# A change to a kernel

A Trainium2 kernel in raw Bass. Each change is traced through the code before it is run; then its result is given, and at the end why.

## The inputs

The reference program's inputs, by name, type and shape:

~~~text
L0_attn_hidden: float32 [8, 1024, 128]
L0_attn_w_norm_in: float32 [128]
L0_attn_w_in_proj: float32 [128, 1544]
L0_attn_conv_w: float32 [256, 1, 4]
L0_attn_conv_b: float32 [256]
L0_attn_w_dt: float32 [8, 256]
L0_attn_b_dt: float32 [256]
L0_attn_A_log: float32 [8]
L0_attn_D: float32 [8]
L0_attn_w_norm_out: float32 [256]
L0_attn_w_out_proj: float32 [256, 128]
L0_ffn_Wg: float32 [128, 8]
L0_ffn_W1: float32 [8, 128, 256]
L0_ffn_b1: float32 [8, 256]
L0_ffn_W2: float32 [8, 256, 128]
L0_ffn_b2: float32 [8, 128]
~~~

## The kernel

This version passes the check below. Parts that the changes do not touch are left out, as marked.

~~~python
from contextlib import ExitStack
import numpy as np
import concourse.bass as bass
from concourse import mybir
ALU = mybir.AluOpType
ACT = mybir.ActivationFunctionType
F32 = mybir.dt.float32
F32R = mybir.dt.float32r
BF16 = mybir.dt.bfloat16
AX = mybir.AxisListType.X
P = 128
BATCH, SEQ, D = 8, 1024, 128
TOK = BATCH * SEQ
TILES = TOK // P
TG = 4
GT = TG * P
GROUPS = TOK // GT
GB = SEQ // GT
DI, NH, HD, NS, KC = 256, 8, 32, 64, 4
# ... lines 20 to 22 left out
NB = DI // P
# ... lines 24 to 30 left out
NE, FH = 8, 256
FB = FH // P
PARTS = 2
HROWS = 32
MASKED = -1e30
ROW = D + 4
C_TOK, C_RANK, C_BIAS, C_SCALE = D, D + 1, D + 2, D + 3
BLK = 2 * P
BUCKET = TOK + BLK
NBLK = 2 * TOK // BLK + NE - 1
class Signal:
    def __init__(self, nc, name, per):
        self.sem, self.per = nc.alloc_semaphore(name), per
    def of(self, idx, k=None):
        return idx * self.per + (self.per if k is None else k)
# ... lines 46 to 52 left out
def route_plan():
    steps = ("turn", "logits", "stats", "norm", "first", "second", "places", "index", "scatter")
    plan = {s: {} for s in steps}
    def put(step, q, *when):
        for gi in when:
            plan[step].setdefault(gi, []).append(q)
    end = (GROUPS, 0)
    for q in range(GROUPS):
        g = q + 2
        if q < GROUPS - 4:
            for step, when in zip(steps, ((g, 1), (g, 2), (g, 3), (g + 1, 0), (g + 1, 0), (g + 1, 1), (g + 1, 2),
                                          (g + 1, 2))):
                put(step, q, when)
            for i in range(TG):
                put("scatter", (q, i), (g + 2, i))
        elif q == GROUPS - 4:
# ... lines 69 to 75 stand in the diff
            for i in range(TG):
                put("scatter", (q, i), end)
        else:
            for step in steps[:-1]:
                put(step, q, end)
            for i in range(TG):
                put("scatter", (q, i), end)
    return plan
def build(nc, hidden, w_norm_in, w_in, conv_w, conv_b, w_dt, b_dt, a_log, d_skip, w_norm_out, w_out,
          wg, w1, b1, w2, b2, out):
    xall = nc.alloc_sbuf_tensor("xall", [P, TILES, ROW], F32)
    buckets = nc.dram_tensor("expert_rows", (NE * BUCKET + BLK, ROW), F32).ap()
    returned = nc.dram_tensor("expert_results", (2 * TOK, D), F32).ap()
    banks = [nc.alloc_psum_tensor(f"bank{i}", [P, 512], F32) for i in range(8)]
    with ExitStack() as front_buffers:
        att = attention(nc, front_buffers, xall, banks, hidden, w_norm_in, w_in, conv_w, conv_b, w_dt, b_dt, a_log,
                        d_skip, w_norm_out, w_out, wg, buckets)
    with ExitStack() as expert_buffers:
        moe = experts(nc, expert_buffers, xall, banks, att, buckets, returned, w1, b1, w2, b2, out)
        with nc.Block() as block:
            @block.sync
            def _(sp):
                att.sync(sp)
# ... lines 99 to 119 left out
def col(i, w=P):
    return slice(i * w, (i + 1) * w)
def attention(nc, buffers, xall, banks, hidden, w_norm_in, w_in, conv_w, conv_b, w_dt, b_dt, a_log,
# ... lines 123 to 125 left out
    def sb(name, shape, dt=F32):
        return buffers.enter_context(nc.sbuf_tensor(name, shape, dt))
    def sig(name, per=1):
        return Signal(nc, name, per)
    PE, DVE, SE, PL = nc.tensor, nc.vector, nc.scalar, nc.gpsimd
    ident = keep("ident", [P, P])
# ... lines 132 to 199 left out
    thi = sb("thi", [P, GT], F32R)
    tlo = sb("tlo", [P, GT], F32R)
# ... lines 202 to 226 left out
    prep = sig("dve_weights_prepared", 1)
# ... lines 228 to 234 left out
    thi_ready = sig("thi_ready")
    tlo_ready = sig("tlo_ready")
# ... lines 237 to 271 left out
    mg_ready = sig("scores_decayed", 2)
# ... lines 273 to 286 left out
    ROUTE = 16
    route = sig("route_steps", ROUTE)
# ... lines 289 to 332 left out
        def __init__(self, g, f, before, seq=None):
# ... lines 334 to 345 left out
    def load_all(sp):
# ... lines 347 to 350 left out
        sp.dma_start(xall[:, 0:TG, 0:D], v[:, 0:TG, :]).then_inc(loaded0, 16)
# ... lines 352 to 354 left out
        sp.dma_start(xall[:, TG:first, 0:D], v[:, TG:first, :]).then_inc(loaded_second, 16)
# ... lines 356 to 368 left out
        sp.dma_start(xall[:, first:TILES, 0:D], v[:, first:TILES, :]).then_inc(loaded1, 16)
# ... lines 370 to 372 left out
    def pool_identity(pl):
        PL.memset(neghalf2[:], -0.5).then_inc(const_step.sem, 1)
        PL.memset(ident[:], 0.0).then_inc(const_step.sem, 1)
# ... lines 376 to 427 left out
    PREP_PROJ = 5
    PREP = PREP_PROJ + NB + 1
    def dve_prepare(dve):
        dve.wait_ge(w_loaded, W_LOADS)
        DVE.tensor_scalar(wf[:, 0:O_DT], wraw[:, 0:O_DT], wn_in[:, 0:1], None, ALU.mult).then_inc(prep.sem, 1)
        dve.wait_ge(prep_pe.sem, 1)
        DVE.tensor_copy(wdt_in_t, banks[7][0:NH, 0:P]).then_inc(prep.sem, 1)
        dve.wait_ge(prep_act.sem, 1)
        DVE.tensor_tensor(wlo[:, 0:O_DT], wf[:, 0:O_DT], whi[:, 0:O_DT].bitcast(F32), ALU.subtract
                          ).then_inc(prep.sem, 1)
        dve.wait_ge(prep_pe.sem, 2)
        DVE.tensor_scalar(wf[:, O_DT:WCOLS], banks[6][:, 0:DI], wn_in[:, 0:1], None, ALU.mult
                          ).then_inc(prep.sem, 1)
        dve.wait_ge(prep_act.sem, 2)
        DVE.tensor_tensor(wlo[:, O_DT:WCOLS], wf[:, O_DT:WCOLS], whi[:, O_DT:WCOLS].bitcast(F32), ALU.subtract
                          ).then_inc(prep.sem, 1)
    def dve_prepare_small(dve):
        dve.wait_ge(v_loaded, V_LOADS)
        for n in range(NB):
            DVE.tensor_scalar(wo[:, n, :], wo_raw[:, n, :], wn_out[:, n:n + 1], None, ALU.mult
                              ).then_inc(prep.sem, 1)
    def dve_prepare_hsum(dve):
        dve.wait_ge(const_step.sem, CONSTS)
        dve.wait_ge(prep_act.sem, 3)
        DVE.tensor_tensor(hsum[:, :, 0:NH], hmask[:],
                          alog[:].rearrange("p (o h) -> p o h", o=1).to_broadcast([P, NB, NH]), ALU.mult
                          ).then_inc(prep.sem, 1)
    def pe_prepare(pe):
        pe.wait_ge(const_step.sem, CONST_IDENT)
        pe.wait_ge(w_loaded, W_LOADS)
        PE.transpose(banks[7][0:NH, 0:P], wraw[:, O_DT:PROJ], ident[:]).then_inc(prep_pe.sem, 1)
        pe.wait_ge(prep.sem, 2)
        PE.matmul(banks[6][:, 0:DI], wdt_in_t, wdt_rows, start=True, stop=True).then_inc(prep_pe.sem, 1)
    def act_prepare(act):
        act.wait_ge(prep.sem, 1)
        SE.activation(whi[:, 0:O_DT], wf[:, 0:O_DT], ACT.Copy).then_inc(prep_act.sem, 1)
        act.wait_ge(loaded0, 16)
        act_h(act, 0, 0, static)
        act.wait_ge(prep.sem, 4)
        SE.activation(whi[:, O_DT:WCOLS], wf[:, O_DT:WCOLS], ACT.Copy).then_inc(prep_act.sem, 1)
        act.wait_ge(v_loaded, V_LOADS)
        SE.activation(alog[:], alog[:], ACT.Exp).then_inc(prep_act.sem, 1)
# ... lines 470 to 498 left out
    def act_h(act, f, par, dyn):
        act.wait_ge(coef_step.sem, coef_step.of(f))
        if due(f - 1):
            act.wait_ge(fr_done.sem, fr_done.of(f - 1, 1))
        for i in range(TG):
            x = xall[:, f * TG + i, 0:D]
            SE.activation(h[:, i, :], x, ACT.Identity, scale=lnt[:, 0, i:i + 1], bias=lnt[:, 4, i:i + 1]
                          ).then_inc(h_ready.sem, 1)
    def pe_front(pe, f, par, fr, key):
        bank = fr.bank(key)
        fr.free(pe, key)
        if key == "h":
            pe.wait_ge(h_ready.sem, h_ready.of(f))
            for i in range(TG):
                mm = PE.transpose(bank[:, col(i)], h[:, i, :], ident[:])
        elif key == "a":
            if isinstance(f, int) and f == 0:
                pe.wait_ge(prep.sem, PREP)
# ... lines 517 to 519 left out
            for k, term in enumerate((dtv, dta)):
                for n in range(NB):
                    for i in range(TG):
                        mm = PE.matmul(bank[i * HROWS:(i + 1) * HROWS, 0:P], hsum[:, n, :], term[:, n, col(i)],
                                       start=k + n == 0, stop=k + n == NB, skip_group_check=True)
        else:
            if key == "x0":
                pe.wait_ge(thi_ready.sem, thi_ready.of(f))
                pe.wait_ge(tlo_ready.sem, tlo_ready.of(f))
                if isinstance(f, int) and f == 0:
                    pe.wait_ge(prep.sem, PREP_PROJ)
# ... lines 531 to 533 left out
            mm = PE.matmul(bank[:], wlo[:, w], thi[:], start=False, stop=True)
# ... lines 535 to 628 left out
    def dve_front(dve, f, par, fr, key, seq=0):
# ... lines 630 to 667 left out
    def pool_history(pl, f, par, first_of_batch):
        if due(f - 2):
            pl.wait_ge(xt_ready.sem, xt_ready.of(f - 2))
        if first_of_batch:
            apart(pl, f)
            PL.memset(xraw[:, par, :, 0:KC - 1], 0.0).then_inc(hist_ready.sem, 1)
        else:
            if due(f - 1):
                pl.wait_ge(xraw_ready.sem, xraw_ready.of(f - 1))
            apart(pl, f)
            PL.tensor_copy(xraw[:, par, :, 0:KC - 1], xraw[:, 1 - par, :, GT:GT + KC - 1]
                           ).then_inc(hist_ready.sem, 1)
# ... lines 680 to 691 left out
    def pe_scores(pe, t, i, g, par):
# ... lines 693 to 698 left out
        for j in range(NP):
            for q in range(2):
                half = slice(q * NS, (q + 1) * NS)
                mm = PE.matmul(banks[4 + q][:, col(j)], bt[par][half, j, col(i)], ct[par][half, j, col(i)],
                               start=True, stop=True, skip_group_check=True)
        mm.then_inc(gg_done.sem, 1)
    def pe_turns(pe, t, i, g, par, fr):
# ... lines 706 to 709 left out
        for n in range(NB):
            mm = PE.transpose(fr.bank("xtr", i)[:, col(n)], xt[par][:, n, c], ident[:])
# ... lines 712 to 714 left out
        for j in range(NP):
            mm = PE.transpose(banks[7][:, col(j)], bt[par][:, j, c], ident[:])
# ... lines 717 to 719 left out
        for n in range(NB):
            PE.matmul(banks[6][:, col(n)], sel_e[:, n, :], parts[:, par, c], start=True, stop=True,
                      skip_group_check=True)
        last = parts[:, par, i * P + P - 1:i * P + P]
        PE.matmul(banks[6][:, DI:DI + NH], last.to_broadcast([P, P]), sel_a[:], start=True, stop=True,
                  skip_group_check=True).then_inc(ee_done.sem, 1)
    def pe_out_tile(pe, t, tp, last=False):
# ... lines 727 to 732 left out
        bank = banks[7]
        for n in range(NB):
            PE.matmul(bank[:, 0:D], y4[:, n, :], wo[:, n, :], start=n == 0, stop=n == NB - 1)
        PE.matmul(bank[:, D:2 * D], ysum[:], ones[:], start=True, stop=True).then_inc(oo_done.sem, 1)
    def pe_y(pe, t, i, g, par, tp, first_tile):
        pe.wait_ge(xtok_ready.sem, xtok_ready.of(t))
        pe.wait_ge(e_ready.sem, e_ready.of(t))
        pe.wait_ge(mg_ready.sem, mg_ready.of(t, 1))
        for slot in range(NH):
            if slot == HH:
                pe.wait_ge(mg_ready.sem, mg_ready.of(t, 2))
# ... lines 744 to 749 left out
        for hd in range(NH):
            q, n = hd % 4, hd // 4
            mm = PE.matmul(banks[6][q * HD:(q + 1) * HD, DI + n * P:DI + (n + 1) * P],
                           state[:, 1 - tp, hd // 2, hd % 2, :], ct[par][:, hd // 2, col(i)],
                           start=True, stop=True, skip_group_check=True)
        mm.then_inc(yy_done.sem, 1)
# ... lines 756 to 759 left out
        for j in range(NP):
            mm = PE.matmul(banks[7][:, col(j, 2 * HD)], btok[:, col(j)], xw[:, col(j, 2 * HD)], start=True,
                           stop=True,
                           skip_group_check=True)
        mm.then_inc(ss_done.sem, 1)
    def act_decays(act, t, tp):
        for hf in range(2):
            act.wait_ge(dd_done.sem, dd_done.of(t, hf + 1))
            if hf == 0 and due(t - 1):
                act.wait_ge(mg_ready.sem, mg_ready.of(t - 1))
# ... lines 770 to 772 left out
    def act_turned(act, t, i, tp, fr):
# ... lines 774 to 777 left out
        SE.activation(xtok[:], fr.bank("xtr", i)[:, 0:DI], ACT.Copy).then_inc(xtok_ready.sem, 1)
# ... lines 779 to 781 left out
        SE.activation(btok[:], banks[7][:], ACT.Copy).then_inc(btok_ready.sem, 1)
# ... lines 783 to 786 left out
        SE.activation(edec[:], banks[6][:, 0:DI + NH], ACT.Exp).then_inc(e_ready.sem, 1)
    def act_square(act, t, tp):
# ... lines 789 to 791 left out
        SE.activation(ysq[:], y4[:], ACT.Square).then_inc(ysq_ready.sem, 1)
    def act_out(act, t, i, par, g):
# ... lines 794 to 797 left out
        SE.activation(og[:, par, i, 0:D + 1], banks[7][:, 0:D + 1], ACT.Copy).then_inc(og_ready.sem, 1)
# ... lines 799 to 825 left out
    def pool_gate(pl, t, i, g, par, tp):
        if i == 0:
            pl.wait_ge(zsig_step.sem, zsig_step.of(g))
        apart(pl, t)
        PL.tensor_tensor(zt[par][:, :, col(i)], zsig[par][:, :, col(i)], zt[par][:, :, col(i)], ALU.mult
                         ).then_inc(zt_ready.sem, 1)
        pl.wait_ge(zt_ready.sem, zt_ready.of(t))
        pl.wait_ge(y_step.sem, y_step.of(t))
        if due(t - 1):
            pl.wait_ge(oo_done.sem, oo_done.of(t - 1))
        apart(pl, t)
        PL.tensor_tensor(y4[:], y1[:], zt[par][:, :, col(i)], ALU.mult).then_inc(y4_ready.sem, 1)
    def dve_scores(dve, t, tp):
        if due(t - 1):
            dve.wait_ge(yy_done.sem, yy_done.of(t - 1))
        for hf in range(2):
# ... lines 842 to 844 left out
            DVE.tensor_tensor(mg[:, heads, :], banks[4 + hf][:].rearrange("p (h l) -> p h l", l=P),
                              m[:, heads, :], ALU.mult).then_inc(mg_ready.sem, 1)
    def dve_y(dve, t, i, par, tp):
# ... lines 848 to 853 left out
        for n in range(NB):
            DVE.scalar_tensor_tensor(out=y2[:, n, :], in0=xt[par][:, n, col(i)], scalar=dcol[:, n:n + 1],
                                     in1=banks[6][:, col(n)], op0=ALU.mult, op1=ALU.add).then_inc(y_step.sem, 1)
        dve.wait_ge(y_step.sem, y_step.of(t, 3))
        DVE.tensor_tensor(y1[:], y1[:], y2[:], ALU.add).then_inc(y_step.sem, 1)
    def dve_state(dve, t, tp, last_of_batch):
        dve.wait_ge(ss_done.sem, ss_done.of(t))
        dve.wait_ge(dec_ready.sem, dec_ready.of(t))
        for q in range(2):
            rows = slice(q * NS, (q + 1) * NS)
            if last_of_batch:
                DVE.memset(state[rows, tp, :, q, :], 0.0).then_inc(state_ready.sem, 1)
# ... lines 866 to 869 left out
    def pool_post1(pl, g, par):
        pl.wait_ge(og_ready.sem, og_ready.of(g * TG + TG - 1))
        apart(pl, g)
        PL.tensor_scalar(pt[:, 0, :], og[:, par, :, D], 1.0 / DI, RMS_EPS, ALU.mult, ALU.add
                         ).then_inc(post_pool1.sem, 1)
        pl.wait_ge(post_pool1.sem, post_pool1.of(g, 1))
        apart(pl, g)
        PL.tensor_tensor(pt[:, 1, :], pt[:, 0, :], neghalf, ALU.pow).then_inc(post_pool1.sem, 1)
# ... lines 878 to 899 left out
    def pool_post2(pl, g):
        pl.wait_ge(post_dve1.sem, post_dve1.of(g))
        apart(pl, g)
        PL.tensor_scalar(pt[:, 2, :], pmv[:, :, 1], LN_EPS, None, ALU.add).then_inc(post_pool2.sem, 1)
        pl.wait_ge(post_pool2.sem, post_pool2.of(g, 1))
        apart(pl, g)
        PL.tensor_tensor(pt[:, 3, :], pt[:, 2, :], neghalf, ALU.pow).then_inc(post_pool2.sem, 1)
# ... lines 907 to 934 left out
    def pool_route_constants(pl):
# ... lines 936 to 943 left out
        PL.iota(counter[:], pattern=[[1, NBLK + 1]], base=0, channel_multiplier=0).then_inc(route_const.sem, 1)
# ... lines 945 to 954 left out
    def pe_wg(pe):
        pe.wait_ge(v_loaded, V_LOADS)
        pe.wait_ge(cleared.sem, 1)
        PE.matmul(banks[5][:, 0:NE], ones[:], wg[:], start=True, stop=True).then_inc(prep_wg.sem, 1)
    def dve_wg(dve):
        dve.wait_ge(prep_wg.sem, 1)
        DVE.scalar_tensor_tensor(out=wgc[:], in0=banks[5][:, 0:NE], scalar=-1.0 / D, in1=wg[:], op0=ALU.mult,
                                 op1=ALU.add).then_inc(prep_wg.sem, 1)
    def pe_route_turn(pe, q, fr):
        pe.wait_ge(x2_ready.sem, x2_ready.of(q))
        fr.free(pe, "turn", q)
        for i in range(TG):
            mm = PE.transpose(fr.bank("turn", q)[:, col(i)], xall[:, q * TG + i, 0:D], ident[:])
        mm.then_inc(x2_turned.sem, 1)
    def act_route_turn(act, q, fr):
# ... lines 970 to 972 left out
        SE.activation(x2t, fr.bank("turn", q)[:], ACT.Copy).then_inc(x2t_ready.sem, 1)
    def pe_route_logits(pe, q, fr):
        pe.wait_ge(x2t_ready.sem, x2t_ready.of(q))
        fr.free(pe, "logits", q)
        for i in range(TG):
            mm = PE.matmul(fr.bank("logits", q)[:, i * NE:(i + 1) * NE], x2t[:, col(i)], wgc[:], start=True,
                           stop=True, skip_group_check=True)
        mm.then_inc(lg_done.sem, 1)
    def act_route_logits(act, q):
        act.wait_ge(lg_done.sem, lg_done.of(q))
        if due(q - 1):
            act.wait_ge(route.sem, route.of(q - 1, 6))
        SE.activation(lg[:].rearrange("p t e -> p (t e)"), route_bank["logits", q][:, 0:TG * NE], ACT.Copy
                      ).then_inc(lg_held.sem, 1)
    def pe_route_places(pe, q, fr):
        pe.wait_ge(route.sem, route.of(q, 14))
# ... lines 989 to 992 left out
        PE.matmul(out_, ones16[0:1, :], base16[0:1, :, :], start=False, stop=True).then_inc(pos_done.sem, 1)
    def dve_route_stats(dve, q):
# ... lines 995 to 997 left out
        for i in range(TG):
            DVE.bn_stats(xst6[:, i, :], xall[:, q * TG + i, 0:D]).then_inc(xstats.sem, 1)
# ... lines 1000 to 1002 left out
    def pool_route_norm(pl, q):
# ... lines 1004 to 1007 left out
        PL.tensor_tensor(xall[:, group(q), C_SCALE], xln[:, 0, :], neghalf, ALU.pow).then_inc(xcoef.sem, 1)
# ... lines 1009 to 1011 left out
    def dve_route_first(dve, q):
        top, rank1 = mtop[:, 0, group(q)], xall[:, group(q), C_RANK:C_RANK + 1]
        dve.wait_ge(lg_held.sem, lg_held.of(q))
        if due(q - 1):
            dve.wait_ge(route.sem, route.of(q - 1))
        else:
            dve.wait_ge(route_const.sem, ROUTE_CONSTS)
        DVE.tensor_reduce(top, lg[:], AX, ALU.max).then_inc(route.sem, 1)
        dve.wait_ge(route.sem, route.of(q, 1))
        DVE.tensor_tensor(hit[:], lg[:], wide(top), ALU.is_equal).then_inc(route.sem, 1)
        dve.wait_ge(route.sem, route.of(q, 2))
        DVE.tensor_tensor(hit[:], hit[:], ranks, ALU.mult).then_inc(route.sem, 1)
        dve.wait_ge(route.sem, route.of(q, 3))
        DVE.tensor_reduce(xall[:, group(q), C_RANK], hit[:], AX, ALU.max).then_inc(route.sem, 1)
        dve.wait_ge(route.sem, route.of(q, 4))
        DVE.tensor_tensor(chosen[:, 0], ranks, rank1.to_broadcast([P, TG, NE]), ALU.is_equal).then_inc(route.sem, 1)
        dve.wait_ge(route.sem, route.of(q, 5))
        DVE.scalar_tensor_tensor(out=left[:], in0=chosen[:, 0], scalar=MASKED, in1=lg[:], op0=ALU.mult, op1=ALU.add
                                 ).then_inc(route.sem, 1)
    def dve_route_second(dve, q):
        top = mtop[:, 1, group(q)]
        dve.wait_ge(route.sem, route.of(q, 6))
        DVE.tensor_reduce(top, left[:], AX, ALU.max).then_inc(route.sem, 1)
        dve.wait_ge(route.sem, route.of(q, 7))
        DVE.tensor_tensor(hit[:], left[:], wide(top), ALU.is_equal).then_inc(route.sem, 1)
        dve.wait_ge(route.sem, route.of(q, 8))
        DVE.tensor_tensor(hit[:], hit[:], ranks, ALU.mult).then_inc(route.sem, 1)
        dve.wait_ge(route.sem, route.of(q, 9))
        DVE.tensor_reduce(rank2[:], hit[:], AX, ALU.max).then_inc(route.sem, 1)
        dve.wait_ge(route.sem, route.of(q, 10))
        DVE.tensor_tensor(chosen[:, 1], ranks, wide(rank2[:]), ALU.is_equal).then_inc(route.sem, 1)
        if due(q - 1):
            dve.wait_ge(pos_done.sem, pos_done.of(q - 1))
        DVE.tensor_copy(count16[:, :, 0:1], total16[:, :, TG:TG + 1]).then_inc(route.sem, 1)
        dve.wait_ge(route.sem, route.of(q, 11))
        DVE.tensor_tensor(count16[:, :, 1:TG + 1].rearrange("p e t -> p t e"), chosen[:, 0], chosen[:, 1], ALU.add
                          ).then_inc(route.sem, 1)
        dve.wait_ge(route.sem, route.of(q, 13))
        DVE.tensor_tensor_scan(total16[:].rearrange("p e t -> p (e t)"), chain16[:].rearrange("p e t -> p (e t)"),
                               count16[:].rearrange("p e t -> p (e t)"), 0.0, ALU.mult, ALU.add
                               ).then_inc(route.sem, 1)
    def dve_route_index(dve, q):
        at = route_bank["places", q][:, 0:NE * TG].rearrange("p (o e t) -> p o t e", o=1, e=NE)
        dve.wait_ge(pos_done.sem, pos_done.of(q))
        DVE.tensor_tensor(spot[:], chosen[:], at.to_broadcast([P, 2, TG, NE]), ALU.mult).then_inc(route.sem, 1)
        dve.wait_ge(route.sem, route.of(q, 15))
        with nc.allow_low_precision(reason="a sum with one term that is not zero, a whole number"):
            DVE.tensor_reduce(row_index[:, :, group(q)], spot[:], AX, ALU.add).then_inc(route.sem, 1)
    def pool_scatter(pl, q, i):
        t = q * TG + i
        pl.wait_ge(route.sem, route.of(q))
        pl.wait_ge(xcoef.sem, xcoef.of(q))
        for k in range(2):
            PL.indirect_dma_start(buckets, bass.IndirectOffsetOnAxis(row_index[:, k, t:t + 1], 0), xall[:, t, :], None
                                  ).then_inc(scattered, 16)
    SCATTERED = 2 * TILES * 16
    def run(eng, what, b, u, last, moe=None):
        g = b * GB + u
        dyn = static if isinstance(b, int) else dynamic
        par = u
# ... lines 1072 to 1078 left out
        for i in range(TG):
            t, tp = g * TG + i, i % 2
# ... lines 1081 to 1146 left out
    def dve_body(dve, t, i, g, f, par, tp, fr, dyn, norm, moe, seq, end_of_batch, begin, fu):
        has_post = not (isinstance(g, int) and g == 0)
# ... lines 1149 to 1165 left out
        if i == 0 and has_post and not (isinstance(g, int) and g == 1):
            dve_post2(dve, g - 2, dyn)
        if f is not None and i == 1:
            dve_conv(dve, f, fu, range(2, 5))
        if i == 2 and has_post:
            dve_post1(dve, g - 1, 1 - par, dyn)
            dve_post1_stats(dve, g - 1)
        if f is not None and i == 3:
            dve_front(dve, f, fu, fr, "parts", fseq)
            dve_front(dve, f, fu, fr, "zheld")
            dve_front(dve, f, fu, fr, "xt")
# ... lines 1177 to 1179 left out
            dve_route_first(dve, q)
        for q in plan("second", g, i):
            dve_route_second(dve, q)
        for q in plan("index", g, i):
            dve_route_index(dve, q)
        dve_y(dve, t, i, par, tp)
        dve_state(dve, t, tp, end_of_batch)
# ... lines 1187 to 1197 stand in the diff
            pool_post2(pl, g - 1)
        for q in plan("norm", g, i):
# ... lines 1200 to 1205 stand in the diff
        for b in range(1, BATCH - 1):
            for u in range(GB):
                run(eng, body, b, u, False)
        for u in range(GB):
            run(eng, body, BATCH - 1, u, True, moe)
    G_LAST, T_LAST = GROUPS - 1, TILES - 1
    def tensor_program(pe, moe):
# ... lines 1213 to 1222 left out
        pe.wait_ge(prep.sem, PREP)
# ... lines 1224 to 1226 left out
        pe_route_places(pe, GROUPS - 3, fr)
# ... lines 1228 to 1262 left out
    def vector_program(dve, moe):
# ... lines 1264 to 1285 left out
        dve_route_index(dve, GROUPS - 3)
        dve_post2(dve, G_LAST - 1, static)
        dve_post1(dve, G_LAST, 1, static)
        dve_post1_stats(dve, G_LAST)
        dve_route_stats(dve, G_LAST - 1)
        dve_route_first(dve, G_LAST - 1)
        dve_post2(dve, G_LAST, static)
        dve_route_second(dve, G_LAST - 1)
        dve_route_stats(dve, G_LAST)
        dve_route_index(dve, G_LAST - 1)
        dve_route_first(dve, G_LAST)
        dve_route_second(dve, G_LAST)
        dve_route_index(dve, G_LAST)
    def gpsimd_program(pl, moe):
        pool_identity(pl)
        pool_norm(pl, 0, static)
        pool_history(pl, 0, 0, True)
        pool_selectors(pl)
        pool_norm(pl, 1, static)
        pool_clear(pl)
        pool_route_constants(pl)
        pl.wait_ge(cleared.sem, CLEARED)
# ... lines 1308 to 1317 stand in the diff
            for i in range(TG):
                pool_scatter(pl, q, i)
    def row_copies(sp, b, u):
        g = GB * b + u
        sp.wait_ge(part_ready.sem, part_ready.of(g))
        if due(g - 2):
            sp.wait_ge(ee_done.sem, ee_done.of((g - 2) * TG + TG - 1))
        for i in range(TG):
            for k in range(PARTS):
                part = csplit[i * HROWS:i * HROWS + NH, u, k, :].bitcast(F32)
                sp.dma_start(parts[32 * k:32 * k + NH, u, col(i)].bitcast(F32), part
                             ).then_inc(rows_ready[u][i], 16)
                sp.dma_start(rows[u][32 * k + NH:32 * k + NH + 1, :, col(i)].bitcast(F32), part
                             ).then_inc(rows_ready[u][i], 16)
    def sync_program(sp):
# ... lines 1333 to 1343 left out
        sp.wait_ge(fr_done.sem, fr_done.of(G_LAST))
        sp.wait_ge(part_ready.sem, part_ready.of(G_LAST))
        sp.wait_ge(ctd_ready.sem, ctd_ready.of(G_LAST))
        sp.wait_ge(xt_ready.sem, xt_ready.of(G_LAST))
        sp.wait_ge(y4_ready.sem, y4_ready.of(G_LAST * TG - 1))
    this = Part()
    this.ident = ident
# ... lines 1351 to 1357 left out
    this.route = route
# ... lines 1359 to 1361 left out
    this.g_last = G_LAST
    this.t_last = T_LAST
# ... lines 1364 to 1368 left out
    this.mg_ready = mg_ready
# ... lines 1370 to 1376 left out
def experts(nc, buffers, xall, banks, att, rows_d, back_d, w1_d, b1_d, w2_d, b2_d, out):
    def sb(name, shape, dt=F32):
        return buffers.enter_context(nc.sbuf_tensor("moe_" + name, shape, dt))
    def sig(name, per=1):
        return Signal(nc, "moe_" + name, per)
    PE, DVE, SE, PL = nc.tensor, nc.vector, nc.scalar, nc.gpsimd
    I32 = mybir.dt.int32
# ... lines 1384 to 1390 stand in the diff
    b2 = sb("b2", [P, NE, D])
    b1row = sb("b1_rows", [NE * FB, P])
    b1 = sb("b1", [P, NE, FB])
    number = sb("numbers", [P, NBLK + 1])
    rows_of = sb("rows_of", [P, NE])
    over = sb("over", [P, NE, 33])
    blocks_of = sb("blocks_of", [P, NE])
    block_end = sb("block_end", [P, NE])
    past = sb("past", [P, NBLK, NE])
    expert = sb("expert", [P, NBLK])
    first_of = sb("first_of", [P, NBLK])
    place = sb("place", [P, NBLK])
    own_rank = sb("own_rank", [P, NBLK])
    pad_at = sb("pad_at", [P, NE], I32)
# ... lines 1405 to 1415 stand in the diff
    share = sb("share", [P, 4, TILES])
    held = [w1[:].rearrange("p e k h -> p (e k h)").bitcast(F32)[:, n * 2 * GT:(n + 1) * 2 * GT] for n in range(4)]
    held += [w1f[:].rearrange("p e h -> p (e h)")[:, n * 2 * GT:(n + 1) * 2 * GT] for n in range(2)]
    pair = [v.rearrange("p (t k d) -> p t k d", t=TG, k=2) for v in held]
    acc = sb("acc", [P, 2, TG, D])
    st6 = sb("st6", [P, TG, 6])
    mv = sb("mv", [P, TG, 2])
    post = sb("post", [P, 2, 4, TG])
    outb = sb("outb", [P, 3, TG, D])
# ... lines 1425 to 1428 left out
    prep = sig("weights_prepared", 1)
# ... lines 1430 to 1435 left out
    hn_ready = sig("h_ready", NT)
    turned = sig("h_turned")
    thi_ready = sig("t_hi_ready")
    tlo_ready = sig("t_lo_ready")
    w1_ready = sig("w1_picked", 2)
    up_done = sig("up_done", FB)
    hid_ready = sig("hidden_ready", FB)
    down_done = sig("down_done")
    dest_ready = sig("destinations_ready")
    y_ready = sig("y_ready")
    returned = [nc.alloc_semaphore(f"moe_rows_returned{n}") for n in range(BACK)]
# ... lines 1447 to 1454 left out
    def act_prepare(act):
        act.wait_ge(loaded, LOADS)
        SE.activation(w1[:, :, 0, :], w1f[:], ACT.Copy).then_inc(prep_act.sem, 1)
    def dve_prepare(dve):
        dve.wait_ge(prep_act.sem, 1)
        DVE.tensor_tensor(w1[:, :, 1, :], w1f[:], w1[:, :, 0, :].bitcast(F32), ALU.subtract).then_inc(prep.sem, 1)
    def pe_count(pe):
        pe.wait_ge(loaded, LOADS)
        pe.wait_ge(att.route.sem, att.route.of(att.g_last, 14))
        PE.transpose(small_bank[:, 2 * NE:2 * NE + NE * FB], b1row[:], ident[0:NE * FB, 0:NE * FB]
                     ).then_inc(prep_pe.sem, 1)
        PE.matmul(small_bank[:, 0:NE], att.ones16[:], att.total16[:, :, TG], start=True, stop=True,
                  skip_group_check=True).then_inc(counted.sem, 1)
    def dve_table(dve):
# ... lines 1469 to 1473 left out
        DVE.tensor_copy(number[:], att.counter[:]).then_inc(table.sem, 1)
        dve.wait_ge(counted.sem, 1)
        DVE.tensor_copy(rows_of[:], small_bank[:, 0:NE]).then_inc(table.sem, 1)
        dve.wait_ge(table.sem, 2)
        DVE.scalar_tensor_tensor(out=pad_at[:], in0=number[:, 0:NE], scalar=float(BUCKET), in1=rows_of[:],
                                 op0=ALU.mult, op1=ALU.add).then_inc(table.sem, 1)
# ... lines 1480 to 1498 left out
        DVE.tensor_tensor(place[:], numbers, first_of[:], ALU.subtract).then_inc(table.sem, 1)
        DVE.tensor_scalar(own_rank[:], expert[:], -1.0, float(NE), ALU.mult, ALU.add).then_inc(table.sem, 1)
        DVE.tensor_scalar(block_expert[:], expert[:], float(NE - 1), None, ALU.min).then_inc(table.sem, 1)
        dve.wait_ge(table.sem, 11)
        DVE.tensor_scalar(place[:], place[:], float(BLK), None, ALU.mult).then_inc(table.sem, 1)
        dve.wait_ge(table.sem, 14)
        DVE.scalar_tensor_tensor(out=first_of[:], in0=expert[:], scalar=float(BUCKET), in1=place[:], op0=ALU.mult,
                                 op1=ALU.add).then_inc(table.sem, 1)
# ... lines 1507 to 1509 left out
    PREP = 2
    def dve_prepare_b1(dve):
        dve.wait_ge(prep_pe.sem, 1)
        DVE.tensor_copy(b1[:].rearrange("p e n -> p (e n)"), small_bank[:, 2 * NE:2 * NE + NE * FB]
                        ).then_inc(prep.sem, 1)
    def dve_gap(dve):
        dve.wait_ge(att.xcoef.sem, att.xcoef.of(att.g_last))
        DVE.tensor_tensor(share[:, 0, :], att.mtop[:, 1, :], att.mtop[:, 0, :], ALU.subtract
                          ).then_inc(share_step.sem, 1)
        dve.wait_ge(share_step.sem, 1)
        DVE.tensor_tensor(share[:, 0, :], share[:, 0, :], xall[:, :, C_SCALE], ALU.mult).then_inc(share_step.sem, 1)
    def act_share(act):
        act.wait_ge(share_step.sem, 2)
        SE.activation(share[:, 1, :], share[:, 0, :], ACT.Exp).then_inc(share_step.sem, 1)
    def dve_share(dve):
        dve.wait_ge(share_step.sem, 3)
        DVE.tensor_scalar(share[:, 0, :], share[:, 1, :], 1.0, None, ALU.add).then_inc(share_step.sem, 1)
        dve.wait_ge(share_step.sem, 4)
        DVE.reciprocal(share[:, 2, :], share[:, 0, :]).then_inc(share_step.sem, 1)
        dve.wait_ge(share_step.sem, 5)
# ... lines 1530 to 1572 stand in the diff
        if b >= 2:
# ... lines 1574 to 1607 stand in the diff
    def dve_dest(dve, b):
        dve.wait_ge(block_loaded[b % IN], 16 * (b // IN + 1))
        if b >= BACK:
            dve.wait_ge(returned[b % BACK], 16 * NT * (b // BACK))
        v = block_in[:, b % IN, :, :]
# ... lines 1613 to 1623 stand in the diff
        pl.wait_ge(y_ready.sem, y_ready.of(b))
        for n in range(NT):
            PL.indirect_dma_start(back_d, bass.IndirectOffsetOnAxis(dest[:, b % BACK, n:n + 1], 0),
                                  yout[:, b % BACK, n, :], None, bounds_check=2 * TOK - 1, oob_is_err=False
                                  ).then_inc(returned[b % BACK], 16)
    def returns(slot):
        return 16 * NT * len(range(slot, NBLK, BACK))
    def act_scale(act, g):
# ... lines 1632 to 1634 left out
        for i in range(TG):
            t = g * TG + i
            SE.activation(acc[:, g % 2, i, :], pair[g % PAIRS][:, i, 0, :], ACT.Copy, scale=share[:, 2, t:t + 1]
# ... lines 1638 to 1663 left out
    def act_norm(act, g):
# ... lines 1665 to 1668 left out
        for i in range(TG):
            SE.activation(outb[:, g % 3, i, :], acc[:, g % 2, i, :], ACT.Identity, scale=c[:, 2, i:i + 1],
                          bias=c[:, 3, i:i + 1]).then_inc(normed.sem, 1)
# ... lines 1672 to 1675 left out
    def sync_program(sp):
# ... lines 1677 to 1680 left out
        sp.dma_start(b2[:], b2_d.rearrange("(o e) d -> o e d", o=1).to_broadcast([P, NE, D])).then_inc(loaded, 16)
# ... lines 1682 to 1686 left out
        sp.wait_ge(att.spare_rows, 16)
        sp.wait_ge(pads_done, 16 * NE)
        sp.wait_ge(table.sem, TABLED)
        sp.wait_ge(att.scattered, att.scattered_all)
        for b in range(NBLK):
# ... lines 1692 to 1694 left out
            at = sp.value_load(block_at[0:1, b:b + 1], min_val=0, max_val=NE * BUCKET)
            sp.dma_start(block_in[:, b % IN], rows_d[bass.ds(at, BLK), :].rearrange("(n p) c -> p n c", p=P)
                         ).then_inc(block_loaded[b % IN], 16)
        for n in range(BACK):
# ... lines 1699 to 1703 left out
        for o in range(GROUPS):
            g = o + PAIRS - 1
            if g < GROUPS:
                if g >= PAIRS:
                    sp.wait_ge(mixed.sem, mixed.of(g - PAIRS))
                sp.dma_start(pair[g % PAIRS], got[:, g * TG:(g + 1) * TG]).then_inc(pair_loaded[g % PAIRS], 16)
            sp.wait_ge(out_ready.sem, out_ready.of(o))
            sp.dma_start(ov[:, o * TG:(o + 1) * TG, :], outb[:, o % 3]).then_inc(stored[o % 3], 16)
        for n in range(3):
            sp.wait_ge(stored[n], 16 * len(range(n, GROUPS, 3)))
# ... lines 1714 to 1736 stand in the diff
                act_scale(act, g)
            if g:
                act_norm(act, g - 1)
    def vector_program(dve):
        dve_table(dve)
# ... lines 1742 to 1754 stand in the diff
        dve_y(dve, NBLK - 1)
        for g in range(GROUPS + 1):
            if g < GROUPS:
                dve_mix(dve, g)
            if g:
                dve_out(dve, g - 1)
    def gpsimd_program(pl):
        for b in range(NBLK):
            pool_return(pl, b)
        for g in range(GROUPS):
# ... lines 1765 to 1795 left out
~~~

## The check

Each version is built for the chip and then run in the instruction-level simulator with its race detector on. The run must end, and the outputs must be finite and agree with the reference within bounds. A version can fail by a data race, a semaphore race, a deadlock, NaN or inf, wrong values, a read of memory that it has not written, or a refusal by the build. The simulator fills memory that was never written with NaN and refuses most reads of bytes that still belong to an earlier tile. The race detector takes semaphore waits and drains, with what follows from them, as order. Queue order serves between TensorE's matmuls and transposes, except in the row-tile case below; on another engine it does not order a compute instruction's write after an earlier compute instruction's read, whatever the distance. It also counts as data races, when nothing orders them, two engines on one PSUM bank and 32-partition quadrant, reads included; two matmuls from different row tiles of one tiling mode into one bank and quadrant; and two Pool instructions in which different Q7 cores both read or both write the same 16 partitions, the cores being counted from each operand's start partition. A wait on an engine's compute instruction covers its earlier compute instructions. Most reads of SBUF or PSUM bytes last written under another tensor's name are refused, padding included.

## Change 1, to the kernel above

~~~diff
--- before.py
+++ after.py
@@ -69,7 +69,7 @@
             for step, when in zip(steps, ((g, 1), (g, 2), (g, 2), (g, 3), (g, 3), (g + 1, 0), (g + 1, 0), (g + 1, 0))):
                 put(step, q, when)
             for i in range(TG):
-                put("scatter", (q, i), (g + 1, 2 + i) if i < 2 else end)
+                put("scatter", (q, i), (g + 1, 2 + i // 2))
         elif q == GROUPS - 3:
             for step, when in zip(steps, ((g, 1), (g, 2), (g, 1), (g, 2), (g, 3), (g, 3), end, end)):
                 put(step, q, when)
@@ -1187,11 +1187,11 @@
     def pool_body(pl, t, i, g, f, par, tp, fr, dyn, norm, moe, seq, end_of_batch, begin, fu):
         pool_tile(pl, t, i, g, par, tp, begin)
         has_post = not (isinstance(g, int) and g == 0)
-        if i == 0 and f is not None:
-            pool_history(pl, f, fu, fu == 0)
-        pool_gate(pl, t, i, g, par, tp)
-        if i == 0 and has_post:
-            pool_post1(pl, g - 1, 1 - par)
+        if i == 0:
+            if f is not None:
+                pool_history(pl, f, fu, fu == 0)
+            if has_post:
+                pool_post1(pl, g - 1, 1 - par)
         if i == 1 and norm:
             pool_norm(pl, g + 2, dyn)
         if i == 3 and has_post:
@@ -1200,6 +1200,7 @@
             pool_route_norm(pl, q)
         for q, k in plan("scatter", g, i):
             pool_scatter(pl, q, k)
+        pool_gate(pl, t, i, g, par, tp)
     def over_sequences(eng, body, moe):
         for u in range(GB):
             run(eng, body, 0, u, False)
@@ -1308,10 +1309,10 @@
         over_sequences(pl, pool_body, moe)
         pool_squares(pl, T_LAST, T_LAST % 2)
         pool_post1(pl, G_LAST, 1)
+        for i in range(2):
+            pool_scatter(pl, GROUPS - 3, i)
+        pool_post2(pl, G_LAST)
         for i in range(2, TG):
-            pool_scatter(pl, GROUPS - 4, i)
-        pool_post2(pl, G_LAST)
-        for i in range(TG):
             pool_scatter(pl, GROUPS - 3, i)
         for q in (GROUPS - 2, GROUPS - 1):
             pool_route_norm(pl, q)
@@ -1384,7 +1385,14 @@
     NT = BLK // P
     IN, BACK, PAIRS = 6, 8, 6
     ident, neghalf, ones = att.ident, att.neghalf, att.ones
-    turn_banks, up_banks, down_banks, small_bank = banks[0:2], banks[2:6], banks[6:8], banks[1]
+    small_bank = banks[1]
+    HN, HT, HB = 3, 3, 3
+    def turn_at(b):
+        return banks[4 + b // 2 % 2][:, b % 2 * BLK:(b % 2 + 1) * BLK]
+    def up_at(b, n):
+        return banks[2 + b % 2][:, n * BLK:(n + 1) * BLK]
+    def down_at(b):
+        return banks[6 + b // 2 % 2][:, b % 2 * NT * D:(b % 2 + 1) * NT * D]
     w1f = sb("w1", [P, NE, FH])
     w1 = sb("w1_parts", [P, NE, 2, FH], F32R)
     w2 = sb("w2", [P, NE, FB, D])
@@ -1405,11 +1413,11 @@
     block_at = sb("block_at", [P, NBLK], I32)
     block_expert = sb("block_expert", [P, NBLK], I32)
     block_in = sb("block_in", [P, IN, NT, ROW])
-    hn = sb("h", [P, 2, NT, D])
-    thi = sb("t_hi", [P, 2, BLK], F32R)
-    tlo = sb("t_lo", [P, 2, BLK], F32R)
-    w1c = sb("w1_now", [P, 2, 2, FH], F32R)
-    b1c = sb("b1_now", [P, 2, FB])
+    hn = sb("h", [P, HN, NT, D])
+    thi = sb("t_hi", [P, HT, BLK], F32R)
+    tlo = sb("t_lo", [P, HT, BLK], F32R)
+    w1c = sb("w1_now", [P, HB, 2, FH], F32R)
+    b1c = sb("b1_now", [P, HB, FB])
     hid = sb("hid", [P, 2, FB, BLK])
     dest = sb("dest", [P, BACK, NT], I32)
     yout = sb("y", [P, BACK, NT, D])
@@ -1530,43 +1538,43 @@
         DVE.tensor_tensor(share[:, 3, :], share[:, 1, :], share[:, 2, :], ALU.mult).then_inc(share_step.sem, 1)
     def act_h(act, b):
         act.wait_ge(block_loaded[b % IN], 16 * (b // IN + 1))
-        if b >= 2:
-            act.wait_ge(turned.sem, turned.of(b - 2))
+        if b >= HN:
+            act.wait_ge(turned.sem, turned.of(b - HN))
         for n in range(NT):
             v = block_in[:, b % IN, n, :]
-            SE.activation(hn[:, b % 2, n, :], v[:, 0:D], ACT.Identity, scale=v[:, C_SCALE:C_SCALE + 1],
+            SE.activation(hn[:, b % HN, n, :], v[:, 0:D], ACT.Identity, scale=v[:, C_SCALE:C_SCALE + 1],
                           bias=v[:, C_BIAS:C_BIAS + 1]).then_inc(hn_ready.sem, 1)
     def pe_turn(pe, b):
         pe.wait_ge(hn_ready.sem, hn_ready.of(b))
-        if b >= 2:
-            pe.wait_ge(tlo_ready.sem, tlo_ready.of(b - 2))
-        elif b == 0:
-            pe.wait_ge(att.route.sem, att.route.of(att.g_last))
+        if b >= 4:
+            pe.wait_ge(tlo_ready.sem, tlo_ready.of(b - 4))
         else:
-            pe.wait_ge(prep.sem, PREP)
+            pe.wait_ge(att.mg_ready.sem, att.mg_ready.of(att.t_last))
         for n in range(NT):
-            mm = PE.transpose(turn_banks[b % 2][:, col(n)], hn[:, b % 2, n, :], ident[:])
+            mm = PE.transpose(turn_at(b)[:, col(n)], hn[:, b % HN, n, :], ident[:])
         mm.then_inc(turned.sem, 1)
     def act_hi(act, b):
         act.wait_ge(turned.sem, turned.of(b))
-        if b >= 2:
-            act.wait_ge(up_done.sem, up_done.of(b - 2))
-        SE.activation(thi[:, b % 2, :], turn_banks[b % 2][:, 0:BLK], ACT.Copy).then_inc(thi_ready.sem, 1)
+        if b >= HT:
+            act.wait_ge(up_done.sem, up_done.of(b - HT))
+        SE.activation(thi[:, b % HT, :], turn_at(b), ACT.Copy).then_inc(thi_ready.sem, 1)
     def dve_lo(dve, b):
         dve.wait_ge(thi_ready.sem, thi_ready.of(b))
-        if b >= 2:
-            dve.wait_ge(up_done.sem, up_done.of(b - 2))
-        DVE.tensor_tensor(tlo[:, b % 2, :], turn_banks[b % 2][:, 0:BLK], thi[:, b % 2, :].bitcast(F32), ALU.subtract
+        if b >= HT:
+            dve.wait_ge(up_done.sem, up_done.of(b - HT))
+        DVE.tensor_tensor(tlo[:, b % HT, :], turn_at(b), thi[:, b % HT, :].bitcast(F32), ALU.subtract
                           ).then_inc(tlo_ready.sem, 1)
     def dve_pick(dve, b):
-        if b >= 2:
-            dve.wait_ge(up_done.sem, up_done.of(b - 2))
-            dve.wait_ge(hid_ready.sem, hid_ready.of(b - 2))
+        if b >= HB:
+            dve.wait_ge(up_done.sem, up_done.of(b - HB))
+            dve.wait_ge(hid_ready.sem, hid_ready.of(b - HB))
         e = dve.value_load(block_expert[0:1, b:b + 1], min_val=0, max_val=NE - 1)
-        DVE.tensor_copy(w1c[:, b % 2].rearrange("p k h -> p (k h)"),
+        dve_expert[b] = e
+        DVE.tensor_copy(w1c[:, b % HB].rearrange("p k h -> p (k h)"),
                         w1[:, bass.ds(e, 1), :, :].rearrange("p o k h -> p (o k h)")).then_inc(w1_ready.sem, 1)
-        DVE.tensor_copy(b1c[:, b % 2, :], b1[:, bass.ds(e, 1), :].rearrange("p o n -> p (o n)")
+        DVE.tensor_copy(b1c[:, b % HB, :], b1[:, bass.ds(e, 1), :].rearrange("p o n -> p (o n)")
                         ).then_inc(w1_ready.sem, 1)
+    dve_expert = {}
     def pe_up(pe, b):
         pe.wait_ge(tlo_ready.sem, tlo_ready.of(b))
         pe.wait_ge(w1_ready.sem, w1_ready.of(b))
@@ -1574,34 +1582,32 @@
             pe.wait_ge(hid_ready.sem, hid_ready.of(b - 2))
         else:
             pe.wait_ge(att.m_ready.sem, att.m_ready.of(att.t_last))
-            pe.wait_ge(att.mg_ready.sem, att.mg_ready.of(att.t_last))
-        p = b % 2
+        hi, lo = thi[:, b % HT, :], tlo[:, b % HT, :]
         for n in range(FB):
-            o = up_banks[p * FB + n][:, 0:BLK]
-            PE.matmul(o, w1c[:, p, 0, col(n)], thi[:, p, :], start=True, stop=False, skip_group_check=True)
-            PE.matmul(o, w1c[:, p, 0, col(n)], tlo[:, p, :], start=False, stop=False, skip_group_check=True)
-            PE.matmul(o, w1c[:, p, 1, col(n)], thi[:, p, :], start=False, stop=True, skip_group_check=True
-                      ).then_inc(up_done.sem, 1)
+            o = up_at(b, n)
+            w = [w1c[:, b % HB, k, col(n)] for k in range(2)]
+            PE.matmul(o, w[0], hi, start=True, stop=False, skip_group_check=True)
+            PE.matmul(o, w[0], lo, start=False, stop=False, skip_group_check=True)
+            PE.matmul(o, w[1], hi, start=False, stop=True, skip_group_check=True).then_inc(up_done.sem, 1)
     def act_hidden(act, b):
         if b >= 2:
             act.wait_ge(down_done.sem, down_done.of(b - 2))
-        p = b % 2
         for n in range(FB):
             act.wait_ge(up_done.sem, up_done.of(b, n + 1))
-            SE.activation(hid[:, p, n, :], up_banks[p * FB + n][:, 0:BLK], ACT.Relu, bias=b1c[:, p, n:n + 1]
+            SE.activation(hid[:, b % 2, n, :], up_at(b, n), ACT.Relu, bias=b1c[:, b % HB, n:n + 1]
                           ).then_inc(hid_ready.sem, 1)
     def pe_down(pe, b):
         e = pe.value_load(block_expert[0:1, b:b + 1], min_val=0, max_val=NE - 1)
         pe.wait_ge(hid_ready.sem, hid_ready.of(b))
-        if b >= 2:
-            pe.wait_ge(y_ready.sem, y_ready.of(b - 2))
-        elif b == 0:
+        if b >= 4:
+            pe.wait_ge(y_ready.sem, y_ready.of(b - 4))
+        elif b < 2:
             pe.wait_ge(att.y_step.sem, att.y_step.of(att.t_last))
         else:
             pe.wait_ge(att.og_ready.sem, att.og_ready.of(att.t_last))
         for i in range(NT):
             for n in range(FB):
-                mm = PE.matmul(down_banks[b % 2][:, col(i)], hid[:, b % 2, n, col(i)],
+                mm = PE.matmul(down_at(b)[:, col(i)], hid[:, b % 2, n, col(i)],
                                w2[:, bass.ds(e, 1), n, :].rearrange("p o d -> p (o d)"), start=n == 0,
                                stop=n == FB - 1, skip_group_check=True)
         mm.then_inc(down_done.sem, 1)
@@ -1613,11 +1619,11 @@
         DVE.scalar_tensor_tensor(out=dest[:, b % BACK, :], in0=v[:, :, C_RANK], scalar=own_rank[:, b:b + 1],
                                  in1=v[:, :, C_TOK], op0=ALU.not_equal, op1=ALU.add).then_inc(dest_ready.sem, 1)
     def dve_y(dve, b):
-        e = dve.value_load(block_expert[0:1, b:b + 1], min_val=0, max_val=NE - 1)
+        e = dve_expert.pop(b)
         dve.wait_ge(down_done.sem, down_done.of(b))
         if b >= BACK:
             dve.wait_ge(returned[b % BACK], 16 * NT * (b // BACK))
-        DVE.tensor_tensor(yout[:, b % BACK, :, :], down_banks[b % 2][:, 0:NT * D].rearrange("p (n d) -> p n d", d=D),
+        DVE.tensor_tensor(yout[:, b % BACK, :, :], down_at(b).rearrange("p (n d) -> p n d", d=D),
                           b2[:, bass.ds(e, 1), :].to_broadcast([P, NT, D]), ALU.add).then_inc(y_ready.sem, 1)
     def pool_return(pl, b):
         pl.wait_ge(dest_ready.sem, dest_ready.of(b))
@@ -1714,23 +1720,25 @@
     def tensor_program(pe):
         pe_count(pe)
         pe_turn(pe, 0)
+        pe_turn(pe, 1)
         for b in range(NBLK):
-            if b + 1 < NBLK:
-                pe_turn(pe, b + 1)
+            if b + 2 < NBLK:
+                pe_turn(pe, b + 2)
             pe_up(pe, b)
             if b:
                 pe_down(pe, b - 1)
         pe_down(pe, NBLK - 1)
     def scalar_program(act):
         act_share(act)
-        act_h(act, 0)
-        act_hi(act, 0)
-        act_h(act, 1)
+        for b in range(3):
+            act_h(act, b)
+        for b in range(2):
+            act_hi(act, b)
         for b in range(NBLK):
-            if b + 1 < NBLK:
-                act_hi(act, b + 1)
             if b + 2 < NBLK:
-                act_h(act, b + 2)
+                act_hi(act, b + 2)
+            if b + 3 < NBLK:
+                act_h(act, b + 3)
             act_hidden(act, b)
         for g in range(GROUPS + 1):
             if g < GROUPS:
@@ -1742,13 +1750,16 @@
         dve_prepare_b1(dve)
         dve_gap(dve)
         dve_pick(dve, 0)
+        dve_pick(dve, 1)
         dve_share(dve)
         dve_lo(dve, 0)
+        dve_lo(dve, 1)
         dve_dest(dve, 0)
         for b in range(NBLK):
+            if b + 2 < NBLK:
+                dve_lo(dve, b + 2)
+                dve_pick(dve, b + 2)
             if b + 1 < NBLK:
-                dve_pick(dve, b + 1)
-                dve_lo(dve, b + 1)
                 dve_dest(dve, b + 1)
             if b:
                 dve_y(dve, b - 1)
~~~

### Trace

1. Diff in order.
 - `route_plan`: group GROUPS-4 scatters at (g+1, 2+i//2), all in the loop.
 - `pool_body`: `pool_post1` joins `pool_history` at i == 0; `pool_gate` moves to the end.
 - Pool tail: GROUPS-3 scatters 0, 1, then `pool_post2(G_LAST)`, then scatters 2, 3.
 - Experts: `turn_at` uses banks 4, 5, `up_at` banks 2, 3, `down_at` banks 6, 7. Each bank holds two halves of 256 fp32.
 - `hn`, `thi`, `tlo`, `w1c`, `b1c` get three slots.
 - `act_h`, `pe_turn`, `act_hi`, `dve_lo`, `dve_pick`, `pe_up`, `act_hidden`, `pe_down`, `dve_y` get the new slots and wait distances. `dve_expert` carries the register value from pick to y.
 - The three programs run turns two blocks ahead.

2. Scatter plan. TOK = 8192, GT = 512, so GROUPS = 16. For q = 12, g = 14; index is at (15, 0), and scatters are at (15, 2) for i = 0, 1 and (15, 3) for i = 2, 3. The tail no longer scatters q = 12, so each tile is scattered once. `pool_scatter` waits `route.of(q)`, which step 16 of the index reaches. `SCATTERED` still counts 2 * TILES * 16.

3. Pool order. Could `pool_post1(g-1)` before `pool_gate(t)` close a cycle? It waits `og_ready.of(g*TG-1)`, tile t-1's output, whose `y4` came from the previous Pool body. `pool_post2` at i == 3 waits on DVE work issued at i == 2. Scatters and norms wait on DVE steps that the DVE body issues before `dve_y`. The ACT and PE bodies are left out, so their exact positions are not shown; no printed line makes a cycle. In the tail, `dve_route_index(dve, GROUPS - 3)` stands before `dve_post1(dve, G_LAST, ...)`, so a scatter before `pool_post2` is served.

4. Ring slots. `act_h(3)` overwrites hn slot 0 after `turned.of(0)`. `act_hi(3)` overwrites thi slot 0 after `up_done.of(0)` = 2. `dve_lo(3)` waits the same value. `dve_pick(3)` waits `up_done.of(0)` and `hid_ready.of(0)`, which cover the readers of w1c and b1c. These SBUF reuses are closed. The growth is 1024 bytes each for hn, thi and tlo, 2048 for w1c and 8 for b1c, 5128 per partition; the total cannot be formed from the printed lines.

5. Deadlock, middle trip b = 10. PE runs turn(12), up(10), down(9). ACT runs hi(12), h(13), hidden(10). DVE runs lo(12), pick(12), dest(11), y(9). lo(12) needs thi(12) and `up_done.of(9)`; hi(12) needs turn(12), which needs hn(12) from ACT trip 9 and tlo(8). up(10) needs tlo(10) and pick(10), from DVE trip 8. hidden(10) needs down(8), from PE trip 9. down(9) needs y(5), from DVE trip 6. No cycle appears. The last trips only drop the guarded calls.

6. First use of the banks. turn(0..3) on banks 4 and 5 wait for the last `mg_ready`, whose DVE instructions read these banks. up(0), up(1) on banks 2, 3 keep `m_ready`. down(0), down(1) on bank 6 wait `y_step`; down(2), down(3) on bank 7 wait `og_ready`. The waits that went, `route.of(g_last)` and `prep`, served banks 0 and 1, which the turns no longer use. Whether routing reads banks 4 or 5 at the end lies in left-out lines.

7. Does sharing the up bank leave ACT and PE on one bank together? Take b = 0. `up_at(0, 0)` is bank 2 columns 0:256, `up_at(0, 1)` bank 2 columns 256:512. PE issues three matmuls for n = 0, the third raising `up_done` to 1, then at once three for n = 1. `act_hidden(0)` at n = 0 does `act.wait_ge(up_done.sem, up_done.of(b, n + 1))` = 0*2+1 = 1 and then reads bank 2 in all 128 partitions. PE has no wait between the n = 0 and n = 1 groups, and ACT's wait covers only the first three matmuls. So the ACT read of bank 2 and the PE writes of n = 1 to bank 2 are unordered. The Trainium skill's PSUM page says disjoint columns of one bank and quadrant still collide, and advises guarding by bank and quadrant. Before the change the halves lay in `up_banks[p * FB + n]`, different banks. Nothing closes this one, and it recurs in every block: at b = 10, ACT waits for 21 while PE writes on towards 22 in the same bank.

8. Turn banks. `turn_at(0)` and `turn_at(1)` are both bank 4. turn(1) waits `hn_ready.of(1)` = 4 and the attention's `mg_ready`. act_hi(0) waits `turned` = 1, which turn(0) alone meets, and reads bank 4. ACT issues h(0), h(1), h(2) before hi(0), so `hn_ready` = 4 does not put hi(0) before turn(1). PE write against ACT read is unordered, and this pair comes before any up block.
 In the steady state turn(b+2) waits hn(b+2), issued after hi(b+1), so ACT is covered there. Is DVE? turn(11) waits only `tlo_ready.of(7)`, with tlo(8) known from up(8); lo(10) reads the same bank 5 (10//2%2 = 1) and is not waited for. That is open too. hi(11) on ACT against lo(10) on DVE is another unordered read pair.

9. Down banks. `down_at(0)` and `down_at(1)` share bank 6. dve_y(0) waits `down_done` = 1; down(1) waits `hid_ready.of(1)` and `y_step` only. up(2), issued ahead of down(1), needs tlo(2) and pick(2), which DVE issues before y(0). So y(0)'s read and down(1)'s write are unordered as well.

10. Accumulation bits. In step 7, `start=True` at n = 1 clears bank 2's bits after group n = 0 has ended, so sums stay right; values are not what breaks. The same holds for the down groups, which run one after another.

11. Operands. `dve_expert[b] = e` is set at pick(b) and popped at y(b) on the same engine, after pick(b+3) at the latest, so at most four values live at once. `down_at(b)` is 256 columns, which fits `(n d)` with d = 128. PSUM is read by ACT and DVE only, one PSUM input each.

12. Weighing. The waits form no cycle in the printed code, and SBUF growth is modest though its total is hidden. Two-engine use of one PSUM bank and quadrant is unordered in the turn, up and down banks. The pair turn(1) against act_hi(0) is met first, and the pair within `pe_up` / `act_hidden` recurs in every block. The forecast is a data race on a PSUM bank.

Verdict before the run: it fails with a data race (chance of passing: 4 in 100).

### Result

The version failed with a data race.

~~~text
PsumBankConflict: PSUM bank conflict (core 0): PE WRITE(bank4) and the earlier Activation READ(bank4) both use PSUM bank 4, partitions 0-31, and nothing orders them: the earlier instruction is Activation instruction #972 and engine PE is only synchronized with Activation instructions through #969.
Prior Instruction I-12711 : ACT Activation wait:S[moe_h_turned]>=1 out=[dt.float32r@moe_t_hi_set:[[768, 128], [1, 256]]] in=[dt.float32@bank4_set:[[512, 128], [1, 256]], 0, 1, 0] func=ActivationFunctionType.Copy  update:S[moe_t_hi_ready]++1
Current Instruction I-7334 :  PE Matmult wait:S[scores_decayed]>=128 out=[dt.float32@bank4_set+256:[[512, 128], [1, 128]]] in=[dt.float32@ident_set:[[128, 128], [1, 128]], dt.float32@moe_h_set+256:[[768, 128], [1, 128]]] start_tensor_calc=True stop_tensor_calc=True is_transpose=True tile_size=(128, 128) tile_position=(0, 0) 
~~~

## Why change 1 failed

Another version passed the same check. Against the failing version:

~~~diff
--- before.py
+++ after.py
@@ -1388,11 +1388,11 @@
     small_bank = banks[1]
     HN, HT, HB = 3, 3, 3
     def turn_at(b):
-        return banks[4 + b // 2 % 2][:, b % 2 * BLK:(b % 2 + 1) * BLK]
+        return banks[4 + b % 2][:, 0:BLK]
     def up_at(b, n):
         return banks[2 + b % 2][:, n * BLK:(n + 1) * BLK]
     def down_at(b):
-        return banks[6 + b // 2 % 2][:, b % 2 * NT * D:(b % 2 + 1) * NT * D]
+        return banks[6 + b % 2][:, 0:NT * D]
     w1f = sb("w1", [P, NE, FH])
     w1 = sb("w1_parts", [P, NE, 2, FH], F32R)
     w2 = sb("w2", [P, NE, FB, D])
@@ -1546,8 +1546,8 @@
                           bias=v[:, C_BIAS:C_BIAS + 1]).then_inc(hn_ready.sem, 1)
     def pe_turn(pe, b):
         pe.wait_ge(hn_ready.sem, hn_ready.of(b))
-        if b >= 4:
-            pe.wait_ge(tlo_ready.sem, tlo_ready.of(b - 4))
+        if b >= 2:
+            pe.wait_ge(tlo_ready.sem, tlo_ready.of(b - 2))
         else:
             pe.wait_ge(att.mg_ready.sem, att.mg_ready.of(att.t_last))
         for n in range(NT):
@@ -1592,16 +1592,16 @@
     def act_hidden(act, b):
         if b >= 2:
             act.wait_ge(down_done.sem, down_done.of(b - 2))
+        act.wait_ge(up_done.sem, up_done.of(b))
         for n in range(FB):
-            act.wait_ge(up_done.sem, up_done.of(b, n + 1))
             SE.activation(hid[:, b % 2, n, :], up_at(b, n), ACT.Relu, bias=b1c[:, b % HB, n:n + 1]
                           ).then_inc(hid_ready.sem, 1)
     def pe_down(pe, b):
         e = pe.value_load(block_expert[0:1, b:b + 1], min_val=0, max_val=NE - 1)
         pe.wait_ge(hid_ready.sem, hid_ready.of(b))
-        if b >= 4:
-            pe.wait_ge(y_ready.sem, y_ready.of(b - 4))
-        elif b < 2:
+        if b >= 2:
+            pe.wait_ge(y_ready.sem, y_ready.of(b - 2))
+        elif b == 0:
             pe.wait_ge(att.y_step.sem, att.y_step.of(att.t_last))
         else:
             pe.wait_ge(att.og_ready.sem, att.og_ready.of(att.t_last))
~~~

The pair is `turn(1)` on PE against `act_hi(0)` on ACT. In the failing version `turn_at` puts blocks 0 and 1 in the two halves of `banks[4]`. `act_hi(0)` waits only `turned.of(0)` = 1 (the message's `moe_h_turned>=1`) and reads columns 0 to 255.

`pe_turn(1)` waits `hn_ready.of(1)` = 4 and `mg_ready.of(att.t_last)` = 63*2+2 = 128, then writes at `bank4_set+256`. ACT issues two instructions each for h(0), h(1) and h(2), then hi(0). With hi(0) at #972, h(1) ends at #969, which is as far as PE is synchronized.

The message states the rule: both use bank 4, partitions 0-31, with nothing ordering them. The Trainium skill's PSUM page says the same of disjoint columns.

The repair gives neighbouring blocks different banks (`banks[4 + b % 2][:, 0:BLK]`). Before a bank is reused, PE waits `tlo_ready.of(b - 2)`, and `dve_lo` itself waits for `thi_ready`, so both readers are finished. That cures the race.

A chip would be exposed too. That page reports `PSUM_COLLISION` and mostly wrong read data for TensorE writes overlapping ScalarE reads in one bank and quadrant. This kernel on a chip: not run.

The trace in hindsight. The forecast was right. Step 8 decided it, naming `turn(1)` against `act_hi(0)` and the `hn_ready` value 4 that stops short of hi(0); #969 against #972 confirms it. Step 3 (norm waits, ACT and PE body positions) and step 6 (routing's last use of banks 4 and 5) rested on left-out lines.

The message settles only the turn pair. The passing version has none of the others: `act.wait_ge(up_done.sem, up_done.of(b))` now covers both halves of the up bank (step 7). `banks[6 + b % 2]` with `y_ready.of(b - 2)` separates the down blocks (step 9). The steady-state turn pairs of step 8 go with the new `turn_at`. Those pairs in the failing version: not run.

To carry over. When a change packs two blocks, or two halves of one block, into a single PSUM bank, check that each reader of the first half is ordered against the PE write of the second, by bank and quadrant. A completion wait on the first half alone does not do this.
